# A change to a kernel

A Trainium2 kernel in raw Bass. Each change is traced through the code before it is run; then its result is given, and at the end why.

## The inputs

From the reference program:

~~~python
kernel_name = 'mk_gnn_preln_d4_gnn_r32_599a65'
~~~

The reference program's inputs, by name, type and shape:

~~~text
x: float32 [3125, 128]
src: int32 [50000]
dst: int32 [50000]
edge_attr_16: float32 [50000, 16]
edge_attr_20: float32 [50000, 20]
edge_attr_32: float32 [50000, 32]
edge_weight1: float32 [50000, 1]
L0_gnn_W_node: float32 [128, 128]
L0_gnn_fc1: float32 [32, 128]
L0_gnn_b1: float32 [128]
L0_gnn_fc2: float32 [128, 128]
L0_gnn_b2: float32 [128]
L0_gnn_fc3: float32 [128, 128]
L0_gnn_b3: float32 [128]
L0_gnn_W_sh: float32 [16, 128]
L0_gnn_aW1: float32 [160, 128]
L0_gnn_ab1: float32 [128]
L0_gnn_aW2: float32 [128, 128]
L0_gnn_ab2: float32 [128]
L0_gnn_aW3: float32 [128, 8]
L0_gnn_ab3: float32 [8]
L0_gnn_W_out: float32 [128, 128]
L1_gnn_W_ee: float32 [277, 128]
L1_gnn_b_ee: float32 [128]
L1_gnn_W_res: float32 [128, 128]
L1_gnn_b_res: float32 [128]
L1_gnn_Wq: float32 [3, 128, 384]
L1_gnn_bq: float32 [3, 384]
L1_gnn_Wk: float32 [3, 128, 384]
L1_gnn_bk: float32 [3, 384]
L1_gnn_Wv: float32 [3, 128, 384]
L1_gnn_bv: float32 [3, 384]
L1_gnn_We: float32 [3, 128, 384]
L1_gnn_be: float32 [3, 384]
L1_gnn_Ws: float32 [3, 128, 128]
L1_gnn_bs: float32 [3, 128]
L1_gnn_W_ctr: float32 [256, 128]
L1_gnn_b_ctr: float32 [128]
L2_gnn_W_self0: float32 [128, 128]
L2_gnn_W_neigh0: float32 [128, 128]
L2_gnn_b0: float32 [128]
L2_gnn_W_self1: float32 [128, 128]
L2_gnn_W_neigh1: float32 [128, 128]
L2_gnn_b1: float32 [128]
L3_gnn_W1: float32 [128, 256]
L3_gnn_b1: float32 [256]
L3_gnn_g1: float32 [256]
L3_gnn_be1: float32 [256]
L3_gnn_W2: float32 [256, 256]
L3_gnn_b2: float32 [256]
L3_gnn_g2: float32 [256]
L3_gnn_be2: float32 [256]
L3_gnn_W3: float32 [256, 128]
L3_gnn_b3: float32 [128]
L3_gnn_g3: float32 [128]
L3_gnn_be3: float32 [128]
~~~

## The kernel

This version passes the check below. Parts that the changes do not touch are left out, as marked.

~~~python
from contextlib import ExitStack, contextmanager
import concourse.bass as bass
from concourse import mybir
F32 = mybir.dt.float32
BF16 = mybir.dt.bfloat16
I32 = mybir.dt.int32
I16 = mybir.dt.int16
ALU = mybir.AluOpType
ACT = mybir.ActivationFunctionType
AX = mybir.AxisListType
RMAX = bass.bass_isa.ReduceOp.max
RADD = bass.bass_isa.ReduceOp.add
N, E, D, H = 3125, 50000, 128, 3
EA, SH, GEO, AH = 32, 16, 20, 8
WN = 42
NW = -(-N // WN)
NP = NW * WN
WH = WN * H
T = 6
S = 128 * T
V, HN, TH = 2, WN // 2, T // 2
HS, HW = S // V, HN * H
NV = NW * V
BM, NB = 3 * WN, NW // 3
CE = 512
NCU, NWU = 4, 3
NC = NCU * -(-E // (NCU * CE))
EP = NC * CE
EW = max(EP, E + S) + 256
# ... lines 30 to 32 left out
GQ = max(q for q in range(1, 7) if EW % q == 0)
NCOL, NCH = 450, 7
WC, NWC = 5, 15
CW = WC * WN
GK = GEO + 1
# ... lines 38 to 49 left out
class Steps:
    def __init__(self, sem, names, ahead=0):
        self.sem, self.per, self.ahead = sem, len(names), ahead
        self.at = {n: k + 1 for k, n in enumerate(names)}
    def of(self, turn, name):
        return (turn + self.ahead) * self.per + self.at[name]
    def prime(self, eng):
        eng.sem_inc(self.sem, self.ahead * self.per)
class Kit:
# ... lines 59 to 65 left out
        self.ps = ctx.enter_context(nc.psum_tensor("ps", [128, 8, 512], F32))
    def keep(self, name, shape, dt=F32):
        return self.ctx.enter_context(self.nc.sbuf_tensor(name, shape, dt))
    @contextmanager
    def phase(self, name):
# ... lines 71 to 73 left out
        def sem(what):
            used.append(sems.enter_context(nc.semaphore(f"{name}_{what}")))
            return used[-1]
        with ExitStack() as bufs:
            def sb(what, shape, dt=F32):
                return bufs.enter_context(nc.sbuf_tensor(f"{name}_{what}", shape, dt))
# ... lines 80 to 88 left out
def bc(ap, shape):
    return ap.to_broadcast(shape)
def prepare(k):
    nc, d = k.nc, k.dram
    k.ident = k.keep("ident", [128, 128])
# ... lines 94 to 97 left out
    k.iota_wn = k.keep("iota_wn", [128, WN])
# ... lines 99 to 102 left out
    k.dl = k.keep("dl_all", [128, NW, T])
    k.sd = k.keep("sd_all", [128, NW, 2 * T], I32)
    k.sd_in = k.ctx.enter_context(nc.semaphore("sd_all_in"))
    inside_in = k.ctx.enter_context(nc.semaphore("inside_in"))
# ... lines 107 to 116 left out
        first = sb("first", [128, 128])
# ... lines 118 to 125 left out
        at = sb("at", [128, 2])
# ... lines 127 to 134 left out
        x_in, dst_in, made, spread, pe_sums, dve = (
            sem(n) for n in ("x_in", "dst_in", "made", "spread", "pe_sums", "dve"))
# ... lines 137 to 238 left out
        at = sp.value_load(k.starts[0:1, bass.ds(w, 1)], min_val=0, max_val=E)
        sp.dma_start(k.sd[:, :, :].rearrange("p w c -> p (w c)")[:, bass.ds(w * (2 * TH), 2 * TH)],
                     k.dram["sd"][bass.ds(at, HS), :].rearrange("(p j) s -> p (j s)", j=TH)).then_inc(k.sd_in, 16)
def layer_norm(k, name, src, out, parts=1, relu=False, gain=None, shift=None, add=False, beside=None):
# ... lines 243 to 250 left out
        centred, squared, var_ok, std_ok, rec_ok, scaled, moved, stored, made = (
            sem(n) for n in ("centred", "squared", "var_ok", "std_ok", "rec_ok", "scaled", "moved", "stored", "made"))
# ... lines 253 to 255 left out
        last = gain is None and not add
# ... lines 257 to 378 left out
        rows = sb("rows", [BM, 4, width])
# ... lines 380 to 382 left out
        made, copied = sem("made"), sem("copied")
# ... lines 384 to 386 left out
            base = sb("base", [128, NW, V, TH])
# ... lines 388 to 436 left out
def edge_messages(k, a_all):
    nc, d = k.nc, k.dram
    U, V = NCU, NWU
    with k.phase("em") as (sb, sem, block, hop):
# ... lines 441 to 444 left out
        bias = sb("bias", [128, 4])
# ... lines 446 to 452 left out
        t1, t2, t3, msg = (sb(n, [128, 2, 4, D]) for n in ("t1", "t2", "t3", "msg"))
        w_in, zeroed, made = sem("w_in"), sem("zeroed"), sem("made")
        idx_in, feat_in = ([sem(f"{n}{u}") for u in range(U)] for n in ("idx_in", "feat_in"))
# ... lines 456 to 459 left out
        act_ = Steps(sem("act"), ["H1", "A1", "H2", "A2"], U)
        act_msg = Steps(sem("act_msg"), ["MSG"], U)
        gathered = Steps(sem("gathered"), ["GA"], U)
        dve_ = Steps(sem("dve"), ["A3", "TB", "TG", "TS"], U)
        HB, AB, SCALE, SHB, A3, ADJ = range(6)
        sd = sb("sd", [128, V, 2 * T], I32)
        base = sb("base", [128, 1])
        srcf, dl, near, blk, res, ok1, ok, key0, key = (sb(n, [128, V, T]) for n in
# ... lines 468 to 500 left out
        def _(sp):
            def load(c, u):
                sp.dma_start(idx[:, u, :], edges[bass.ds(c, 1), :, :].rearrange("c p q -> (c p) q")).then_inc(idx_in[u], 16)
                sp.wait_ge(late.sem, late.of(c - U, "SH"))
                sp.dma_start(feat[0:EA, u, :], d["ea32"][bass.ds(c, 1), :, :].rearrange("c p q -> (c p) q")).then_inc(feat_in[u], 16)
                sp.dma_start(feat[EA:EA + SH, u, :], d["sh16"][bass.ds(c, 1), :, :].rearrange("c p q -> (c p) q")).then_inc(feat_in[u], 16)
# ... lines 507 to 510 left out
            def load_window(w, v):
                at = sp.value_load(k.starts[0:1, bass.ds(w * 2, 1)], min_val=0, max_val=E)
                sp.wait_ge(keyed.sem, keyed.of(w - V, "DL"))
# ... lines 514 to 547 left out
        def _(pool):
# ... lines 549 to 555 left out
            with pool.Fori(0, NC // U) as i:
                for u in range(U):
# ... lines 558 to 562 left out
                    for j in range(4):
                        pool.indirect_dma_start(out=gs[:, u, j, :], out_offset=None, in_=d["rows0"],
                                                in_offset=bass.IndirectOffsetOnAxis(ap=idx[:, u, 2 * j:2 * j + 1], axis=0)
                                                ).then_inc(rows_in[u], 16)
                        pool.indirect_dma_start(out=gd[:, u, j, :], out_offset=None, in_=d["rows0d"],
                                                in_offset=bass.IndirectOffsetOnAxis(ap=idx[:, u, 2 * j + 1:2 * j + 2], axis=0)
                                                ).then_inc(rows_in[u], 16)
        @block.tensor
        def _(pe):
# ... lines 572 to 606 left out
            def turn(c, u, i, beside):
                begin(c, u, i)
                finish(c - 1, (u - 1) % U)
                middle(c, u)
                beside()
# ... lines 612 to 631 left out
        def _(act):
# ... lines 633 to 641 left out
            def turn(c, u, i, beside):
                layers(c, u)
                message(c - 1, (u - 1) % U, i if u else i - 1)
                beside()
# ... lines 646 to 661 left out
        def _(dve):
# ... lines 663 to 680 left out
            def turn(c, u, i, beside):
                ends(c, u, i)
                beside()
                finish(c - 1, (u - 1) % U)
# ... lines 685 to 724 left out
def edge_softmax(k, a_all):
    nc, d = k.nc, k.dram
    ns = NC * 4
    with k.phase("es") as (sb, sem, block, hop):
        part, most, total, inv = (sb(n, [128, AH]) for n in ("part", "most", "total", "inv"))
        part2 = sb("part2", [128, AH])
        dst = sb("dst", [128, ns], I32)
        pair = sb("pair", [128, ns, 2])
        dst_in, dst_ok, masked, dve, pooled, exped, out = (sem(n) for n in ("dst_in", "dst_ok", "masked", "dve", "pooled", "exped", "out"))
        flat = a_all[:, :, :, :].rearrange("p c j h -> p (c j) h")
        by_head = a_all[:, :, :, :].rearrange("p c j h -> p h (c j)")
        last = a_all[:, NC - NCU:NC, :, :].rearrange("p c j h -> p c (j h)")
        whole = bc
        @block.sync
        def _(sp):
# ... lines 740 to 744 left out
            sp.dma_start(d["pair"][0:EP, :].rearrange("(c p j) s -> p c (j s)", p=128, j=4),
                         pair[:, :, :].rearrange("p (c j) s -> p c (j s)", j=4)).then_inc(out, 16)
            sp.wait_ge(out, 16)
        @block.gpsimd
        def _(pool):
            pool.affine_select(out=last, in_=last, compare_op=ALU.is_ge, fill=-1e30,
                               base=(E - (NC - NCU) * CE) // 4 - 1, pattern=[[-CE // 4, NCU], [0, 4 * AH]], channel_multiplier=-1).then_inc(masked, 1)
# ... lines 752 to 756 left out
        def _(act):
            act.wait_ge(dve, 2)
            nc.scalar.activation(flat, flat, ACT.Exp).then_inc(exped, 1)
            act.wait_ge(dst_in, 16)
            nc.scalar.activation(pair[:, :, 1], dst[:, :], ACT.Copy).then_inc(dst_ok, 1)
        @block.vector
        def _(v):
            v.wait_ge(masked, 1)
            nc.vector.tensor_reduce(part[:, :], by_head, AX.X, ALU.max).then_inc(dve, 1)
            v.wait_ge(pooled, 1)
            nc.vector.tensor_tensor(flat, flat, whole(most[:, :].unsqueeze(1), [128, ns, AH]), ALU.subtract).then_inc(dve, 1)
            v.wait_ge(exped, 1)
            nc.vector.tensor_reduce(part2[:, :], by_head, AX.X, ALU.add).then_inc(dve, 1)
            v.wait_ge(pooled, 2)
            nc.vector.reciprocal(inv[:, :], total[:, :]).then_inc(dve, 1)
            v.wait_ge(dve, 4)
            nc.vector.tensor_scalar(part[:, :], inv[:, :], 1.0 / AH, None, ALU.mult).then_inc(dve, 1)
            v.wait_ge(dve, 5)
            nc.vector.tensor_tensor(flat, flat, whole(part[:, :].unsqueeze(1), [128, ns, AH]), ALU.mult).then_inc(dve, 1)
            v.wait_ge(dve, 6)
# ... lines 777 to 800 stand in the diff
            with sp.If(sp.value_load(k.fits[0:1, 0:1], min_val=0, max_val=1) == 1):
# ... lines 802 to 901 stand in the diff
        loads = []
        prog = []
        for p, ts in enumerate(terms):
            row = []
            for n, (src, feat) in enumerate(ts):
                w = sb(f"w{p}_{n}", [128, D])
                loads.append((w[:, :], src))
# ... lines 909 to 911 left out
        if bias is not None:
            bt = sb("bt", [128, parts])
            loads.append((bt[:, :], bias))
        w_in, summed, moved, stored = (sem(n) for n in ("w_in", "summed", "moved", "stored"))
        tmp = sb("tmp", [128, 2, NCOL])
        @block.sync
        def _(sp):
            k.clear_old(sp)
            for to, src in loads:
                sp.dma_start(to, src).then_inc(w_in, 16)
# ... lines 922 to 933 left out
        def _(dve):
            dve.wait_ge(w_in, 16 * len(loads))
            for n in range(NCH * parts):
# ... lines 937 to 939 left out
                src = k.ps[:, n % 4, 0:NCOL]
                if bt is None:
                    if add is None:
                        nc.vector.tensor_copy(outT[:, p, cols], src).then_inc(stored, 1)
                    else:
                        nc.vector.tensor_tensor(outT[:, p, cols], add[:, cols], src, ALU.add).then_inc(stored, 1)
# ... lines 946 to 953 left out
def geometry_parts(k, part):
    nc, d = k.nc, k.dram
    rows, size, pieces = GK * GQ, EW // GQ, 4
# ... lines 957 to 1003 left out
def attention_queries(k, l, x, wait_parts=False):
    nc, d = k.nc, k.dram
    U = 3
    with k.phase(f"aq{l}") as (sb, sem, block, hop):
# ... lines 1008 to 1021 left out
        act_ = Steps(sem("act"), [f"QK{h}" for h in range(H)] + ["HI0", "HI1"], U)
        dve_ = Steps(sem("dve"), ["REST0", "REST1", "MID", "LO"], U)
# ... lines 1024 to 1052 left out
        def _(pe):
# ... lines 1054 to 1058 left out
            def first(c):
# ... lines 1060 to 1088 left out
        def _(act):
# ... lines 1090 to 1092 left out
            def queries(c, u):
                act.wait_ge(pe_q, c + 1)
                for h in range(H):
                    nc.scalar.activation(q[:, u, h, :], k.ps[:, h // 2, (h % 2) * CW:(h % 2 + 1) * CW], ACT.Identity,
                                         bias=hb[:, 0, h:h + 1]).then_inc(act_q.sem, 1)
            def keys(c, u, i):
                act.wait_ge(out[u], i * outs + outs)
                for h in range(H):
                    act.wait_ge(pe_both, c * H + h + 1)
                    nc.scalar.activation(qt[:, u, :, :, h, :].rearrange("p w t n -> p t w n"),
                                         k.ps[:, 4 + h, 0:2 * CW].rearrange("p (t w n) -> p t w n", t=2, n=HN),
                                         ACT.Copy).then_inc(act_.sem, 1)
                act.wait_ge(pe_geo, c + 1)
                for n in range(2):
                    nc.scalar.activation(part[:, u, 0, :, heads[n], :].rearrange("p w h n -> p h w n"), geo_bank(n),
                                         ACT.Copy).then_inc(act_.sem, 1)
            queries(0, 0)
            with act.Fori(0, NWC // U - 1) as i:
# ... lines 1111 to 1119 left out
        def _(dve):
            for h in range(H):
                dve.wait_ge(mixed, h + 1)
                nc.vector.tensor_copy(eg[:, h, :], k.ps[:, h, 0:D + GK]).then_inc(mixed_c, 1)
            dve_.prime(dve)
            s = dve_.sem
            with dve.Fori(0, NWC // U) as i:
                for u in range(U):
                    c = U * i + u
                    for n in range(2):
                        dve.wait_ge(act_.sem, act_.of(c, f"HI{n}"))
                        nc.vector.tensor_tensor(rest[:, u, :, heads[n], :].rearrange("p w h n -> p h w n"), geo_bank(n),
                                                part[:, u, 0, :, heads[n], :].rearrange("p w h n -> p h w n"), ALU.subtract
                                                ).then_inc(s, 1)
                    dve.wait_ge(s, dve_.of(c, "REST1"))
                    nc.vector.tensor_copy(part[:, u, 1, :, :, :], rest[:, u, :, :, :]).then_inc(s, 1)
                    dve.wait_ge(s, dve_.of(c, "MID"))
                    nc.vector.tensor_tensor(part[:, u, 2, :, :, :], rest[:, u, :, :, :], part[:, u, 1, :, :, :],
                                            ALU.subtract).then_inc(s, 1)
def attention_windows(k, l):
# ... lines 1140 to 1151 stand in the diff
        y = sb("y", [128, U, T, F])
        sel = sb("sel", [128, U, T, HN], BF16)
        off = sb("off", [128, U, T, H, HN], BF16)
        yT = sb("yT", [D, U, 2, S])
        p = sb("p", [M, U, HS])
        pT = sb("pT", [128, U, TH, M])
# ... lines 1158 to 1164 stand in the diff
        weights_turned = Steps(sem("weights_turned"), ["PT"], U)
        summed = Steps(sem("summed"), ["AG"], U)
        yT_ok = Steps(sem("yT_ok"), ["T0", "T1", "T2"], U)
        pT_ok = Steps(sem("pT_ok"), ["P"], U)
        exped = Steps(sem("exped"), ["E"], U)
# ... lines 1170 to 1186 stand in the diff
                             d["qt"][bass.ds(w, 1), :, :, :].rearrange("w k t n -> (w k) (t n)")).then_inc(in_[u], 16)
                sp.dma_start(qs[:, u, :, :].rearrange("k v n -> k (v n)"),
                             d["qs"][bass.ds(w, 1), :, :].rearrange("w k n -> (w k) n")).then_inc(in_[u], 16)
            def store(w, u):
                sp.wait_ge(ag_ok.sem, ag_ok.of(w, "AG"))
                for v in range(V):
                    sp.dma_start(d["agr"][bass.ds(w, 1), v * HW:(v + 1) * HW, :].rearrange("w k n -> (w k) n"),
                                 agr[64 * v:64 * v + HW, u, :]).then_inc(out[u], 16)
            k.clear_old(sp)
            with sp.If(sp.value_load(k.fits[0:1, 0:1], min_val=0, max_val=1) == 1):
                for u in range(U):
                    load(u, u)
                with sp.Fori(0, NW // U - 1) as i:
                    for u in range(U):
                        w = U * i + u
                        load(w + U, u)
# ... lines 1203 to 1206 left out
                    sp.wait_ge(out[u], 32 * (NW // U + 1))
        @block.gpsimd
        def _(pool):
            with pool.If(pool.value_load(k.fits[0:1, 0:1], min_val=0, max_val=1) == 1):
                with pool.Fori(0, NW // U) as i:
                    for u in range(U):
# ... lines 1213 to 1223 stand in the diff
            def turn_features(w, u, i):
                pe.wait_ge(rows_in[u], (i + 1) * 16 * T + rows_base[u])
                pe.wait_ge(ready.sem, ready.of(w, "DX"))
                for n in range(3):
                    pe.wait_ge(yT_ok.sem, yT_ok.of(w - 1, f"T{n}"))
                    for q in range(4):
                        what, j = divmod(4 * n + q, T)
                        m = nc.tensor.transpose(k.ps[:, n, q * 128:(q + 1) * 128],
                                                y[:, u, j, what * D:(what + 1) * D], k.ident[:, :])
# ... lines 1233 to 1241 stand in the diff
                pe.wait_ge(ready.sem, ready.of(w, "OFF"))
                for j in range(TH):
                    for v in range(V):
                        nc.tensor.matmul(rows_(v)[:, j * 128:(j + 1) * 128],
                                         off[:, u, v * TH + j, :, :].rearrange("p h n -> p (h n)"), k.far[:, :],
                                         start=False, stop=False)
                pe.wait_ge(yT_ok.sem, yT_ok.of(w, "T2"))
                for t in range(2):
                    for v in range(V):
                        m = nc.tensor.matmul(rows_(v), qt[:, u, v, t, :], yT[:, u, t, v * HS:(v + 1) * HS],
                                             start=False, stop=t == 1)
                m.then_inc(scored.sem, 1)
            def turn_weights(w, u, i):
                pe.wait_ge(exped.sem, exped.of(w, "E"))
                pe.wait_ge(pT_ok.sem, pT_ok.of(w - 1, "P"))
                for j in range(TH):
                    m = nc.tensor.transpose(k.ps[:, TURN, j * M:(j + 1) * M], p[:, u, j * 128:(j + 1) * 128], k.ident[0:M, 0:M])
                m.then_inc(weights_turned.sem, 1)
            def sums(w, u, i):
                pe.wait_ge(pT_ok.sem, pT_ok.of(w, "P"))
                pe.wait_ge(ag_ok.sem, ag_ok.of(w - 1, "AG"))
                for j in range(TH):
                    for v in range(V):
# ... lines 1265 to 1288 stand in the diff
        def _(act):
            def copy_features(w, u, i):
                for n in range(3):
                    act.wait_ge(turned.sem, turned.of(w, f"T{n}"))
                    act.sem_inc(hop["act"], 1)
                    act.wait_ge(scored.sem, scored.of(w - U, "S"))
                    nc.scalar.activation(yT[:, u, :, :].rearrange("p t s -> p (t s)")[:, n * 512:(n + 1) * 512], k.ps[:, n, :],
                                         ACT.Copy).then_inc(yT_ok.sem, 1)
            def exponentials(w, u, i):
# ... lines 1298 to 1304 stand in the diff
                act.sem_inc(hop["act"], 1)
                act.wait_ge(summed.sem, summed.of(w - U, "AG"))
                nc.scalar.activation(pT[:, u, :, :].rearrange("p j m -> p (j m)"), k.ps[:, TURN, 0:TH * M], ACT.Copy).then_inc(pT_ok.sem, 1)
            def copy_sums(w, u, i):
                act.wait_ge(summed.sem, summed.of(w, "AG"))
                act.sem_inc(hop["act"], 1)
                act.wait_ge(out[u], (i + 1) * 32)
# ... lines 1312 to 1336 stand in the diff
        def _(dve):
            def weigh(w, u, i):
# ... lines 1339 to 1345 stand in the diff
                nc.vector.tensor_tensor(sel[:, u, :, :], bc(k.iota_wn[:, 0:HN].unsqueeze(1), [128, T, HN]),
                                        bc(k.dl[:, bass.ds(w, 1), :].rearrange("p w t -> p (w t)").unsqueeze(2), [128, T, HN]),
                                        ALU.is_equal).then_inc(s, 1)
                dve.wait_ge(s, ready.of(w, "SEL"))
                nc.vector.tensor_scalar(off[:, u, :, :, :], bc(sel[:, u, :, :].unsqueeze(2), [128, T, H, HN]), -1.0, None,
                                        ALU.add).then_inc(s, 1)
# ... lines 1352 to 1358 stand in the diff
                s = soft.sem
                dve.wait_ge(exped.sem, exped.of(w, "E"))
# ... lines 1361 to 1384 stand in the diff
    nc, d = k.nc, k.dram
    U = 3
    with k.phase(f"ao{l}") as (sb, sem, block, hop):
        wv = sb("wv", [D, H * D])
        we = sb("we", [D, H * D])
        w_eeT = sb("w_eeT", [D, 2 * D + GK + 1])
# ... lines 1391 to 1394 left out
        bias = sb("bias", [D, 1])
        ex = sb("ex", [D, H * D])
        eg = sb("eg", [GK, H * D])
# ... lines 1398 to 1401 left out
        ax, ad = (sb(n, [D, U, WC * V, H, HN]) for n in ("ax", "ad"))
        ag = sb("ag", [GK, U, WC * V, H, HN])
# ... lines 1404 to 1406 left out
        turned = Steps(sem("turned"), ["T0", "T1"], U)
        pe_ = Steps(sem("pe"), ["OUT"], U)
        act_ = Steps(sem("act"), ["AX0", "AD0", "AG0", "AX1", "AD1", "AG1"], U)
        dve_ = Steps(sem("dve"), ["OWN", "Y", "OUT"] + (["RELU"] if l else []), U)
# ... lines 1411 to 1415 left out
        def _(sp):
            k.clear_old(sp)
            for to, src in loads:
                sp.dma_start(to, src).then_inc(w_in, 16)
            sp.dma_start(has[:, :], d["deg"].partition_broadcast(128)).then_inc(deg_in, 16)
            with sp.Fori(0, NWC // U) as i:
                for u in range(U):
                    c = U * i + u
                    sp.wait_ge(pe_.sem, pe_.of(c - U, "OUT"))
# ... lines 1425 to 1532 left out
def attention_layers(k):
    nc, d = k.nc, k.dram
    with ExitStack() as l1:
# ... lines 1536 to 1552 left out
        dense(k, "ctr", k.xT[:, :].unsqueeze(1), [[(d["W_ctr"][0:D, :], h0[:, 0, :]), (d["W_ctr"][D:2 * D, :], x[:, 0, :])]],
              bias=d["b_ctr"], add=k.xT[:, :])
# ... lines 1555 to 1584 left out
def aggregate(k, name, h, out, scale, parts=1, loops=False, bias=None):
# ... lines 1586 to 1589 left out
    with k.phase(name) as (sb, sem, block, hop):
# ... lines 1591 to 1594 left out
        scaled, turned, hi_ok, rest_ok, mid_ok, lo_ok, summed, added, times_ok, stored = (
# ... lines 1596 to 1603 left out
        def windows(c):
            return min(AW, NW - c * AW)
# ... lines 1606 to 1656 left out
        def _(dve):
            with dve.If(dve.value_load(k.fits[0:1, 0:1], min_val=0, max_val=1) == 1):
# ... lines 1659 to 1684 left out
                for n, (c, p) in enumerate(chunks):
# ... lines 1686 to 1688 left out
                    sums = k.ps[:, 2 + n % 4, 0:size]
# ... lines 1690 to 1705 left out
def adjacency_layers(k):
    nc, d = k.nc, k.dram
    x3 = k.xT[:, :].unsqueeze(1)
    with ExitStack() as both:
# ... lines 1710 to 1712 left out
        with ExitStack() as l2:
            h, sums, h1 = (l2.enter_context(nc.sbuf_tensor(f"l2_{n}", [128, 1, NP], F32)) for n in ("h", "sums", "h1"))
# ... lines 1715 to 1719 left out
        with ExitStack() as l3:
            a, b = (l3.enter_context(nc.sbuf_tensor(f"l3_{n}", [128, 2, NP], F32)) for n in ("a", "b"))
            col = l3.enter_context(nc.sbuf_tensor("l3_col", [128, 10], F32))
            with k.phase("l3w") as (sb, sem, block, hop):
                w_in = sem("w_in")
                at = 0
# ... lines 1726 to 1747 left out
def general_sums(k, name, out, rows=None, weights=None, deg=None, h=None, scale=None, parts=1, loops=False, bias=None):
    nc, d = k.nc, k.dram
    with k.phase(name) as (sb, sem, block, hop):
        sd = sb("sd", [128, 2 * T], I32)
        pair = sb("pair", [128, T, 2])
        row = sb("row", [128, T, parts * D])
        bases = sb("bases", [128, NW])
        dl = sb("dl", [128, T])
        sel = sb("sel", [128, T, WN])
        wsel = sb("wsel", [128, T, WN])
# ... lines 1758 to 1761 left out
        bias_in, idx_in, made, table_ok, scaled, turned, copied, node_out, deg_in, ended = (sem(n) for n in (
            "bias_in", "idx_in", "made", "table_ok", "scaled", "turned", "copied", "node_out", "deg_in", "ended"))
        rows_in = k.general_rows.pop() if rows is None else None
        pe_ = Steps(sem("pe"), ["SUM"], 1)
        dve_ = Steps(sem("dve"), ["DL", "SEL", "WSEL", "ADD"] + (["DEG"] if deg is not None else []), 1)
        loaded = 16 * (1 + (weights is not None) + (rows is not None))
        last = dve_.per - 1
# ... lines 1769 to 1790 left out
                    sp.wait_ge(dve_.sem, dve_.of(NG * NW - 1, "DEG"))
# ... lines 1792 to 1828 left out
                        pe.wait_ge(dve_.sem, dve_.of(t, "WSEL"))
# ... lines 1830 to 1872 left out
                        dve.wait_ge(pe_.sem, pe_.of(t, "SUM"))
# ... lines 1874 to 1900 left out
    W = D if l == 0 else 2 * D
    JH = T // 2
    SCALE = float(D) ** -0.5
# ... lines 1904 to 1906 left out
        sd = sb("sd", [128, 2 * T], I32)
# ... lines 1908 to 1913 left out
        dl = sb("dl", [128, T])
        sel = sb("sel", [128, T, WN], BF16)
# ... lines 1916 to 1920 left out
        one, now = sb("one", [WH, 1]), sb("now", [WH, 1])
        agr = sb("agr", [WH, NW, SW])
        rows_in = k.general_rows.pop()
        made, out = sem("made"), sem("out")
        names = (["DL", "SEL", "OFF0", "OFF", "A", "B"], ["DL", "SEL", "OFF0", "OFF", "A", "B"], ["DL", "SEL", "OFF0", "OFF", "A", "B", "C"])
        ps_ = range(3)
        idx_in = [sem(f"idx_in{n}") for n in ps_]
        q_in = [sem(f"q_in{n}") for n in ps_]
        dx_ok = [Steps(sem(f"dx_ok{n}"), ["DX"], 1) for n in ps_]
        turned = [Steps(sem(f"turned{n}"), ["T0", "T1", "T2"], 1) for n in ps_]
        yT_ok = [Steps(sem(f"yT_ok{n}"), ["T0", "T1", "T2"], 1) for n in ps_]
        scored = [Steps(sem(f"scored{n}"), ["S"] + (["PT", "SUM"] if n == 2 else []), 1) for n in ps_]
        exped = [Steps(sem(f"exped{n}"), ["E"] + (["P0", "P1"] if n == 2 else []), 1) for n in ps_]
        dve_ = [Steps(sem(f"dve{n}"), names[n], 1) for n in ps_]
# ... lines 1935 to 2034 left out
                                act.wait_ge(scored[n].sem, scored[n].of(t, "S"))
# ... lines 2036 to 2071 left out
                                dve.wait_ge(scored[n].sem, scored[n].of(t, "S"))
# ... lines 2073 to 2077 left out
                                dve.wait_ge(exped[n].sem, exped[n].of(t, "E"))
# ... lines 2079 to 2083 left out
                                dve.wait_ge(scored[n].sem, scored[n].of(t, "SUM"))
# ... lines 2085 to 2097 left out
def gnn_kernel(nc, dram, out):
    with ExitStack() as ctx:
        k = Kit(nc, dram, ctx)
        prepare(k)
        with ExitStack() as l0:
# ... lines 2103 to 2109 left out
            with ExitStack() as l0a:
                a_all = l0a.enter_context(nc.sbuf_tensor("a_all", [128, NC, 4, AH], F32))
# ... lines 2112 to 2136 left out
    src = np.zeros(EW, np.int32)
# ... lines 2138 to 2184 left out
~~~

## The check

Each version is built for the chip and then run in the instruction-level simulator with its race detector on. The run must end, and the outputs must be finite and agree with the reference within bounds. A version can fail by a data race, a semaphore race, a deadlock, NaN or inf, wrong values, a read of memory that it has not written, or a refusal by the build. The simulator fills memory that was never written with NaN and refuses most reads of bytes that still belong to an earlier tile.

## Change 1, to the kernel above

~~~diff
--- before.py
+++ after.py
@@ -777,24 +777,22 @@
             nc.vector.tensor_reduce(pair[:, :, 0], flat, AX.X, ALU.add).then_inc(dve, 1)
 def window_sums(k, aggT):
     nc, d = k.nc, k.dram
-    U, LAG = 5, 2
-    R = 32 + HN
+    U = 5
     with k.phase("ws") as (sb, sem, block, hop):
-        pair = sb("pair", [128, U, V, TH, 2])
-        msg = sb("msg", [128, U, V, TH * D])
-        sel = sb("sel", [128, U, T, HN], BF16)
-        wsel = sb("wsel", [128, U, T, HN])
+        pair = sb("pair", [128, U, T, 2])
+        msg = sb("msg", [128, U, T * D])
+        base = sb("base", [128, 1])
+        dl = sb("dl", [128, U, T])
+        sel = sb("sel", [128, U, T, WN], BF16)
+        wsel = sb("wsel", [128, U, T, WN])
         one = sb("one", [128, 1], BF16)
-        rows = sb("rows", [R, U, D])
         deg = sb("deg", [1, NP])
-        made, cleared = sem("made"), sem("cleared")
-        in_ = [sem(f"in{u}") for u in range(U)]
+        made = sem("made")
+        pair_in, msg_in = ([sem(f"{n}{u}") for u in range(U)] for n in ("pair_in", "msg_in"))
         deg_out = sem("deg_out")
-        dve_ = Steps(sem("dve"), ["SEL", "WSEL"], U)
-        pe_ = Steps(sem("pe"), ["AGG", "DEG"], U)
-        act_ = Steps(sem("act"), ["ROWS", "DEG"], U)
-        turned = Steps(sem("turned"), ["TURN"], U)
-        moved = Steps(sem("moved"), ["AGG"], U)
+        dve_ = Steps(sem("dve"), ["DL", "SEL", "WSEL", "BASE"], U)
+        pe_ = Steps(sem("pe"), ["DEG", "AGG"], U)
+        act_ = Steps(sem("act"), ["DEG", "AGG"], U)
         @block.sync
         def _(sp):
             k.clear_old(sp)
@@ -802,100 +800,79 @@
                 with sp.Fori(0, NW // U) as i:
                     for u in range(U):
                         w = U * i + u
-                        sp.wait_ge(pe_.sem, pe_.of(w - U, "DEG"))
-                        for v in range(V):
-                            at = sp.value_load(k.starts[0:1, bass.ds(w * V + v, 1)], min_val=0, max_val=E)
-                            sp.dma_start(pair[:, u, v, :, :].rearrange("p j s -> p (j s)"),
-                                         d["pair"][bass.ds(at, HS), :].rearrange("(p j) s -> p (j s)", j=TH)).then_inc(in_[u], 16)
-                            sp.dma_start(msg[:, u, v, :], d["msg"][bass.ds(at, HS), :].rearrange("(p j) f -> p (j f)", j=TH)
-                                         ).then_inc(in_[u], 16)
+                        at = sp.value_load(k.starts[0:1, bass.ds(w * V, 1)], min_val=0, max_val=E)
+                        sp.wait_ge(pe_.sem, pe_.of(w - U, "AGG"))
+                        sp.dma_start(msg[:, u, :], d["msg"][bass.ds(at, S), :].rearrange("(p j) f -> p (j f)", j=T)).then_inc(msg_in[u], 16)
                 sp.wait_ge(act_.sem, act_.of(NW - 1, "DEG"))
                 sp.dma_start(d["deg"].unsqueeze(0), deg[:, :]).then_inc(deg_out, 16)
                 sp.wait_ge(deg_out, 16)
         @block.gpsimd
         def _(pool):
+            pool.memset(base[:, :], 0.0).then_inc(made, 1)
             pool.memset(one[:, :], 1.0).then_inc(made, 1)
         @block.vector
         def _(dve):
-            nc.vector.memset(k.ps[0:64, 0:U, 0:D], 0.0).then_inc(cleared, 1)
             with dve.If(dve.value_load(k.fits[0:1, 0:1], min_val=0, max_val=1) == 1):
                 dve_.prime(dve)
+                dve.wait_ge(made, 2)
                 s, of = dve_.sem, dve_.of
                 with dve.Fori(0, NW // U) as i:
                     for u in range(U):
                         w = U * i + u
-                        dve.wait_ge(pe_.sem, pe_.of(w - U, "DEG"))
-                        nc.vector.tensor_tensor(sel[:, u, :, :], bc(k.iota_wn[:, 0:HN].unsqueeze(1), [128, T, HN]),
-                                                bc(k.dl[:, bass.ds(w, 1), :].rearrange("p w t -> p (w t)").unsqueeze(2), [128, T, HN]),
-                                                ALU.is_equal).then_inc(s, 1)
+                        dve.wait_ge(pair_in[u], (i + 1) * 16)
+                        dve.wait_ge(s, of(w - 1, "BASE"))
+                        nc.vector.tensor_scalar(dl[:, u, :], pair[:, u, :, 1], base[:, 0:1],
+                                                None, ALU.subtract).then_inc(s, 1)
+                        dve.wait_ge(s, of(w, "DL"))
+                        nc.vector.tensor_tensor(sel[:, u, :, :], bc(k.iota_wn[:, :].unsqueeze(1), [128, T, WN]),
+                                                bc(dl[:, u, :].unsqueeze(2), [128, T, WN]), ALU.is_equal).then_inc(s, 1)
                         dve.wait_ge(s, of(w, "SEL"))
-                        dve.wait_ge(in_[u], (i + 1) * 64)
-                        nc.vector.tensor_tensor(wsel[:, u, :, :], sel[:, u, :, :],
-                                                bc(pair[:, u, :, :, 0:1].rearrange("p v j s -> p (v j) s"), [128, T, HN]),
+                        nc.vector.tensor_tensor(wsel[:, u, :, :], sel[:, u, :, :], bc(pair[:, u, :, 0:1], [128, T, WN]),
                                                 ALU.mult).then_inc(s, 1)
+                        nc.vector.tensor_scalar(base[:, :], base[:, :], float(WN), None, ALU.add).then_inc(s, 1)
         @block.tensor
         def _(pe):
-            def sums(w, u):
+            def sums(w, u, i):
+                pe.wait_ge(dve_.sem, dve_.of(w, "SEL"))
+                pe.wait_ge(act_.sem, act_.of(w - U, "AGG"))
+                for j in range(T):
+                    m = nc.tensor.matmul(k.ps[0:1, u, D:D + WN], one[:, :], sel[:, u, j, :], start=j == 0, stop=j == T - 1)
+                m.then_inc(pe_.sem, 1)
                 pe.wait_ge(dve_.sem, dve_.of(w, "WSEL"))
-                pe.wait_ge(act_.sem, act_.of(w - U, "DEG"))
-                for j in range(TH):
-                    for v in range(V):
-                        m = nc.tensor.matmul(k.ps[32 * v:32 * v + HN, u, 0:D], wsel[:, u, v * TH + j, :],
-                                             msg[:, u, v, j * D:(j + 1) * D], start=j == 0, stop=j == TH - 1)
+                pe.wait_ge(msg_in[u], (i + 1) * 16)
+                for j in range(T):
+                    m = nc.tensor.matmul(k.ps[:, u, 0:WN], msg[:, u, j * D:(j + 1) * D], wsel[:, u, j, :],
+                                         start=j == 0, stop=j == T - 1)
                 m.then_inc(pe_.sem, 1)
-                for j in range(TH):
-                    m = nc.tensor.matmul(k.ps[0:1, u, D:D + WN], one[:, :],
-                                         sel[:, u, :, :].rearrange("p (v j) n -> p j v n", v=V)[:, j, :, :],
-                                         start=j == 0, stop=j == TH - 1)
-                m.then_inc(pe_.sem, 1)
-            def turn(w, u):
-                pe.wait_ge(act_.sem, act_.of(w, "ROWS"))
-                pe.wait_ge(moved.sem, moved.of(w - 2, "AGG"))
-                pe.sem_inc(hop["pe"], 1)
-                nc.tensor.transpose(k.ps[:, U + u % 3, 0:R], rows[:, u, :], k.ident[0:R, 0:R]).then_inc(turned.sem, 1)
-            def windows(i, first=False):
-                for u in range(U):
-                    sums(U * i + u, u)
-                    if u >= LAG or not first:
-                        turn(U * i + u - LAG, (u - LAG) % U)
-            pe.wait_ge(cleared, 1)
-            pe.wait_ge(made, 1)
+            pe.wait_ge(made, 2)
             with pe.If(pe.value_load(k.fits[0:1, 0:1], min_val=0, max_val=1) == 1):
                 pe_.prime(pe)
-                turned.prime(pe)
-                windows(0, first=True)
-                with pe.Fori(1, NW // U) as i:
-                    windows(i)
-                for w in range(NW - LAG, NW):
-                    turn(w, w % U)
+                with pe.Fori(0, NW // U) as i:
+                    for u in range(U):
+                        sums(U * i + u, u, i)
         @block.scalar
         def _(act):
-            def copy(w, u):
-                act.wait_ge(pe_.sem, pe_.of(w, "DEG"))
-                act.wait_ge(turned.sem, turned.of(w - U, "TURN"))
+            def load(w, u):
+                at = act.value_load(k.starts[0:1, bass.ds(w * V, 1)], min_val=0, max_val=E)
+                act.wait_ge(pe_.sem, pe_.of(w - U, "AGG"))
+                act.dma_start(pair[:, u, :, :].rearrange("p j s -> p (j s)"),
+                              d["pair"][bass.ds(at, S), :].rearrange("(p j) s -> p (j s)", j=T)).then_inc(pair_in[u], 16)
+            def place(w, u):
+                act.wait_ge(pe_.sem, pe_.of(w, "AGG"))
                 act.sem_inc(hop["act"], 1)
-                nc.scalar.activation(rows[:, u, :], k.ps[0:R, u, 0:D], ACT.Copy).then_inc(act_.sem, 1)
                 nc.scalar.activation(deg[:, bass.ds(w * WN, WN)], k.ps[0:1, u, D:D + WN], ACT.Copy).then_inc(act_.sem, 1)
-            def place(w, u):
-                act.wait_ge(turned.sem, turned.of(w, "TURN"))
-                act.sem_inc(hop["act"], 1)
-                nc.scalar.activation(aggT[:, bass.ds(w * WN, WN)].rearrange("p (v n) -> p v n", v=V),
-                                     k.ps[:, U + u % 3, 0:64].rearrange("p (v n) -> p v n", v=V)[:, :, 0:HN],
-                                     ACT.Copy).then_inc(moved.sem, 1)
-            def windows(i, first=False):
-                for u in range(U):
-                    copy(U * i + u, u)
-                    if u >= LAG or not first:
-                        place(U * i + u - LAG, (u - LAG) % U)
+                nc.scalar.activation(aggT[:, bass.ds(w * WN, WN)], k.ps[:, u, 0:WN], ACT.Copy).then_inc(act_.sem, 1)
             with act.If(act.value_load(k.fits[0:1, 0:1], min_val=0, max_val=1) == 1):
                 act_.prime(act)
-                moved.prime(act)
-                windows(0, first=True)
-                with act.Fori(1, NW // U) as i:
-                    windows(i)
-                for w in range(NW - LAG, NW):
-                    place(w, w % U)
-                act.wait_ge(moved.sem, moved.of(NW - 1, "AGG"))
+                for u in range(U):
+                    load(u, u)
+                with act.Fori(0, NW // U - 1) as i:
+                    for u in range(U):
+                        place(U * i + u, u)
+                        load(U * i + u + U, u)
+                for u in range(U):
+                    place(NW - U + u, u)
+                act.wait_ge(act_.sem, act_.of(NW - 1, "AGG"))
 def dense(k, name, outT, terms, bias=None, relu=False, add=None, parts=1):
     nc = k.nc
     with k.phase(name) as (sb, sem, block, hop):
@@ -1140,12 +1117,12 @@
     nc, d = k.nc, k.dram
     U = 5
     W = D if l == 0 else 2 * D
-    F = W + GK if l else 2 * D + GK
+    F, G0 = 288, 2 * D
     M = 64 + HW
     SCALE = float(D) ** -0.5
     table = d[f"lrows{l}"]
     with k.phase(f"aw{l}") as (sb, sem, block, hop):
-        sd = sb("sd", [128, U, 2 * T], I32)
+        src = sb("src", [128, U, T], I32)
         geoS = sb("geoS", [KS, U, S], BF16)
         qt = sb("qt", [D, U, V, 2, HW])
         qs = sb("qs", [KS, U, V, HW], BF16)
@@ -1158,7 +1135,8 @@
         mx, neg, den, den3, inv = (sb(n, [M, U]) for n in ("mx", "neg", "den", "den3", "inv"))
         agr = sb("agr", [M, U, SW])
         cleared = sem("cleared")
-        idx_in, in_, out = ([sem(f"{n}{u}") for u in range(U)] for n in ("idx_in", "in", "out"))
+        in_, out = ([sem(f"{n}{u}") for u in range(U)] for n in ("in", "out"))
+        indexed = Steps(sem("indexed"), ["SRC"], U)
         rows_in, rows_base = k.rows_in, list(k.rows_base)
         turned = Steps(sem("turned"), ["T0", "T1", "T2"], U)
         scored = Steps(sem("scored"), ["S"], U)
@@ -1170,17 +1148,14 @@
         ag_ok = Steps(sem("ag_ok"), ["AG"], U)
         ready = Steps(sem("ready"), ["DX", "SEL", "OFF"], U)
         soft = Steps(sem("soft"), ["MAX", "NEG", "DEN", "INV"], U)
-        SCORE, TURN, SUM = 3, 5, 7
+        SCORE, TURN, SUM = (3, 4, 3, 4, 6), 5, 7
         @block.sync
         def _(sp):
             def load(w, u):
                 at = [sp.value_load(k.starts[0:1, bass.ds(w * V + v, 1)], min_val=0, max_val=E) for v in range(V)]
                 sp.wait_ge(summed.sem, summed.of(w - U, "AG"))
                 for v in range(V):
-                    sp.dma_start(sd[:, u, 2 * TH * v:2 * TH * (v + 1)],
-                                 d["sd"][bass.ds(at[v], HS), :].rearrange("(p j) s -> p (j s)", j=TH)).then_inc(idx_in[u], 16)
-                for v in range(V):
-                    sp.dma_start(y[:, u, TH * v:TH * (v + 1), F - GK:F],
+                    sp.dma_start(y[:, u, TH * v:TH * (v + 1), G0:G0 + GK],
                                  d["geo"][bass.ds(at[v], HS), :].rearrange("(p j) f -> p j f", j=TH)).then_inc(in_[u], 16)
                     sp.dma_start(geoS[:, u, v * HS:(v + 1) * HS], d["geoS"][:, bass.ds(at[v], HS)]).then_inc(in_[u], 16)
                 sp.dma_start(qt[:, u, :, :, :].rearrange("k v t n -> k (v t n)"),
@@ -1213,11 +1188,11 @@
                         w = U * i + u
                         pool.wait_ge(summed.sem, summed.of(w - U, "AG"))
                         pool.sem_inc(hop["pool"], 1)
-                        pool.wait_ge(idx_in[u], (i + 1) * 32)
+                        pool.wait_ge(indexed.sem, indexed.of(w, "SRC"))
                         pool.sem_inc(hop["pool"], 1)
                         for j in range(T):
                             pool.indirect_dma_start(out=y[:, u, j, 0:W], out_offset=None, in_=table,
-                                                    in_offset=bass.IndirectOffsetOnAxis(ap=sd[:, u, 2 * j:2 * j + 1], axis=0)
+                                                    in_offset=bass.IndirectOffsetOnAxis(ap=src[:, u, j:j + 1], axis=0)
                                                     ).then_inc(rows_in[u], 16)
         @block.tensor
         def _(pe):
@@ -1233,9 +1208,9 @@
                     m.then_inc(turned.sem, 1)
             def scores(w, u, i):
                 pe.wait_ge(in_[u], (i + 1) * 96)
-                pe.wait_ge(exped.sem, exped.of(w - 1, "E"))
+                pe.wait_ge(exped.sem, exped.of(w - 1 if u == 0 else w - 2, "E"))
                 def rows_(v):
-                    return k.ps[64 * v:64 * v + HW, SCORE, 0:HS]
+                    return k.ps[64 * v:64 * v + HW, SCORE[u], 0:HS]
                 for v in range(V):
                     nc.tensor.matmul(rows_(v), qs[:, u, v, :],
                                      geoS[:, u, v * HS:(v + 1) * HS].rearrange("f (p j) -> f j p", j=TH), start=True, stop=False)
@@ -1265,24 +1240,27 @@
                         m = nc.tensor.matmul(k.ps[64 * v:64 * v + HW, SUM, 0:SW], pT[:, u, j, 64 * v:64 * v + HW],
                                              y[:, u, v * TH + j, 0:SW], start=j == 0, stop=j == TH - 1)
                 m.then_inc(summed.sem, 1)
-            def turn(w, u, i):
+            def turn(w, u, i, first=False, last=False):
                 before = (w - 1, (u - 1) % U, i if u else i - 1)
-                turn_features(w, u, i)
-                turn_weights(*before)
                 scores(w, u, i)
-                sums(*before)
-            pe.wait_ge(cleared, 2)
+                if not first:
+                    turn_weights(*before)
+                if not last:
+                    turn_features(w + 1, (u + 1) % U, i if u < U - 1 else i + 1)
+                if not first:
+                    sums(*before)
+            pe.wait_ge(cleared, 4)
             with pe.If(pe.value_load(k.fits[0:1, 0:1], min_val=0, max_val=1) == 1):
                 for s in (turned, scored, weights_turned, summed):
                     s.prime(pe)
                 turn_features(0, 0, 0)
-                scores(0, 0, 0)
+                turn(0, 0, 0, first=True)
                 with pe.Fori(0, NW // U - 1) as i:
                     for u in range(1, U):
                         turn(U * i + u, u, i)
                     turn(U * i + U, 0, i + 1)
                 for u in range(1, U):
-                    turn(NW - U + u, u, NW // U - 1)
+                    turn(NW - U + u, u, NW // U - 1, last=u == U - 1)
                 turn_weights(NW - 1, U - 1, NW // U - 1)
                 sums(NW - 1, U - 1, NW // U - 1)
         @block.scalar
@@ -1298,7 +1276,7 @@
                 act.wait_ge(soft.sem, soft.of(w, "NEG"))
                 act.sem_inc(hop["act"], 1)
                 act.wait_ge(weights_turned.sem, weights_turned.of(w - U, "PT"))
-                nc.scalar.activation(p[:, u, :], k.ps[0:M, SCORE, 0:HS], ACT.Exp, bias=neg[:, u:u + 1], scale=SCALE,
+                nc.scalar.activation(p[:, u, :], k.ps[0:M, SCORE[u], 0:HS], ACT.Exp, bias=neg[:, u:u + 1], scale=SCALE,
                                      accum_out=den[:, u:u + 1]).then_inc(exped.sem, 1)
             def copy_weights(w, u, i):
                 act.wait_ge(weights_turned.sem, weights_turned.of(w, "PT"))
@@ -1312,25 +1290,28 @@
                 act.wait_ge(soft.sem, soft.of(w, "INV"))
                 act.sem_inc(hop["act"], 1)
                 nc.scalar.activation(agr[:, u, :], k.ps[0:M, SUM, 0:SW], ACT.Copy, scale=inv[:, u:u + 1]).then_inc(ag_ok.sem, 1)
-            def turn(w, u, i):
+            def turn(w, u, i, first=False, last=False):
                 before = (w - 1, (u - 1) % U, i if u else i - 1)
-                copy_features(w, u, i)
-                copy_weights(*before)
+                if not first:
+                    copy_weights(*before)
+                if not last:
+                    copy_features(w + 1, (u + 1) % U, i if u < U - 1 else i + 1)
                 exponentials(w, u, i)
-                copy_sums(*before)
+                if not first:
+                    copy_sums(*before)
             with act.If(act.value_load(k.fits[0:1, 0:1], min_val=0, max_val=1) == 1):
                 for s in (yT_ok, pT_ok, exped, ag_ok):
                     s.prime(act)
                 for u in range(U):
                     act.sem_inc(out[u], 32)
                 copy_features(0, 0, 0)
-                exponentials(0, 0, 0)
+                turn(0, 0, 0, first=True)
                 with act.Fori(0, NW // U - 1) as i:
                     for u in range(1, U):
                         turn(U * i + u, u, i)
                     turn(U * i + U, 0, i + 1)
                 for u in range(1, U):
-                    turn(NW - U + u, u, NW // U - 1)
+                    turn(NW - U + u, u, NW // U - 1, last=u == U - 1)
                 copy_weights(NW - 1, U - 1, NW // U - 1)
                 copy_sums(NW - 1, U - 1, NW // U - 1)
         @block.vector
@@ -1339,7 +1320,7 @@
                 dve.wait_ge(rows_in[u], (i + 1) * 16 * T + rows_base[u])
                 dve.wait_ge(in_[u], (i + 1) * 96)
                 dve.wait_ge(summed.sem, summed.of(w - U, "AG"))
-                nc.vector.tensor_tensor(y[:, u, :, D:2 * D], y[:, u, :, W - D:W], bc(y[:, u, :, F - GK:F - GK + 1], [128, T, D]),
+                nc.vector.tensor_tensor(y[:, u, :, D:2 * D], y[:, u, :, W - D:W], bc(y[:, u, :, G0:G0 + 1], [128, T, D]),
                                         ALU.mult).then_inc(ready.sem, 1)
             def mask(w, u, i):
                 s = ready.sem
@@ -1352,7 +1333,7 @@
             def maximum(w, u, i):
                 s = soft.sem
                 dve.wait_ge(scored.sem, scored.of(w, "S"))
-                nc.vector.tensor_reduce(mx[:, u:u + 1], k.ps[0:M, SCORE, 0:HS], AX.X, ALU.max).then_inc(s, 1)
+                nc.vector.tensor_reduce(mx[:, u:u + 1], k.ps[0:M, SCORE[u], 0:HS], AX.X, ALU.max).then_inc(s, 1)
                 dve.wait_ge(s, soft.of(w, "MAX"))
                 nc.vector.tensor_scalar(neg[:, u:u + 1], mx[:, u:u + 1], FLOOR, -SCALE, ALU.max, ALU.mult).then_inc(s, 1)
             def denominator(w, u, i):
@@ -1361,24 +1342,37 @@
                 nc.vector.tensor_scalar(den3[:, u:u + 1], den[:, u:u + 1], 1e-16, float(H), ALU.add, ALU.mult).then_inc(s, 1)
                 dve.wait_ge(s, soft.of(w, "DEN"))
                 nc.vector.reciprocal(inv[:, u:u + 1], den3[:, u:u + 1]).then_inc(s, 1)
-            def turn(w, u, i, more=True):
+            def indices(w, u):
+                nc.vector.tensor_copy(src[:, u, :].unsqueeze(1), k.sd[:, bass.ds(w, 1), :].rearrange("p w (t s) -> p w t s", s=2)[:, :, :, 0]
+                                      ).then_inc(indexed.sem, 1)
+            def turn(w, u, i, first=False, last=False, more=True):
+                if more:
+                    indices(w + U - 1, (u - 1) % U)
+                if not last:
+                    after = (w + 1, (u + 1) % U, i if u < U - 1 else i + 1)
+                    weigh(*after)
+                    mask(*after)
+                if not first:
+                    denominator(w - 1, (u - 1) % U, i if u else i - 1)
                 maximum(w, u, i)
-                if more:
-                    weigh(w + 1, (u + 1) % U, i if u < U - 1 else i + 1)
-                    mask(w + 1, (u + 1) % U, i if u < U - 1 else i + 1)
-                denominator(w, u, i)
-            nc.vector.memset(k.ps[32:64, SCORE, :], 0.0).then_inc(cleared, 1)
-            nc.vector.memset(k.ps[32:64, SUM, :], 0.0).then_inc(cleared, 1)
+            for bank in sorted(set(SCORE)) + [SUM]:
+                nc.vector.memset(k.ps[32:64, bank, :], 0.0).then_inc(cleared, 1)
             with dve.If(dve.value_load(k.fits[0:1, 0:1], min_val=0, max_val=1) == 1):
                 ready.prime(dve)
                 soft.prime(dve)
+                indexed.prime(dve)
+                for u in range(U - 1):
+                    indices(u, u)
                 weigh(0, 0, 0)
                 mask(0, 0, 0)
+                turn(0, 0, 0, first=True)
                 with dve.Fori(0, NW // U - 1) as i:
-                    for u in range(U):
+                    for u in range(1, U):
                         turn(U * i + u, u, i)
-                for u in range(U):
-                    turn(NW - U + u, u, NW // U - 1, more=u < U - 1)
+                    turn(U * i + U, 0, i + 1)
+                for u in range(1, U):
+                    turn(NW - U + u, u, NW // U - 1, last=u == U - 1, more=False)
+                denominator(NW - 1, U - 1, NW // U - 1)
         for u in range(U):
             k.rows_base[u] += NW // U * 16 * T
 def attention_outputs(k, l, h0, x, outT):
~~~

### Trace

1. Hunks in order.
- `window_sums` buffers: `pair` becomes [128,5,6,2], `msg` [128,5,768], `sel`/`wsel` widen from 21 to 42 columns, and `base` and `dl` are new. `rows`, `cleared`, `turned`, `moved` and `in_` go. `pair_in` and `msg_in` come, and the step names change.
- `window_sums` engines: one 768-row load per window, `msg` on SP and `pair` on ACT. Features are summed straight into [128,42] of bank u, degree into columns 128:170 of that bank.
- `attention_windows`: `F` is 288, geometry sits at `G0` = 256, and `sd` gives way to `src`/`indexed` fed from `k.sd`. `SCORE` becomes (3,4,3,4,6), four memsets raise `cleared`, and the turns are reordered on PE, ACT and DVE.

2. Sizes. NW = 75, so NW // U = 15. HW = 63 and M = 127. NC = 100 and EP = 51200, so a read of 768 rows from at most E = 50000 ends at 50768. `edge_softmax` stores `pair` for rows 0:EP, and column 1 is written by `nc.scalar.activation(pair[:, :, 1], dst[:, :], ACT.Copy)`. The value of the padded destinations is in unprinted lines. Their weights are exp of -1e30 less the maximum, zero, so they add nothing to features.

3. Does one 768-row read cover a window and match its selection? The two old halves had 384 rows each, both under `fits`, and the second half starts where the first ends, so a fitting window has at most 768 rows. Row p*6+j lands at `pair[p,u,j]` and at `msg[p,u,j*128:...]`, the same j. `dl` = destination - 42w. Edges of the next window give 42 or more and match nothing in `iota_wn`. The matmul has `msg` as stationary [128,128] and `wsel` as moving [128,42], both fp32, so it gives features by nodes, which is `aggT`'s layout without a transpose.

4. `window_sums` DVE counts. Prime is 5*4 = 20. At w = 0, `of(-1, "BASE")` = 4*4+4 = 20, met. DL makes 21, SEL 22, WSEL 23, BASE 24; at w = 1 the wait is 24. At w = 74 the wait is 78*4+4+... with turn 73+5 = 78, giving 316; 20 + 74*4 = 316. BASE overwrites `base` only after SEL's wait on DL, so the reader has finished.

5. Is a rewrite of `sel[:, u]` ordered after PE's read, now that DVE has no wait on `pe_`? At w = 5, DVE waits `pair_in[0]` >= 32. That load was issued after ACT's `act.wait_ge(pe_.sem, pe_.of(w - U, "AGG"))`, and AGG of window 0 follows its DEG in PE order, so both matmul groups reading the slot are over. The chain runs PE, ACT, DMA, DVE and closes. `pair` itself is safe likewise, since AGG waits for WSEL. `msg` is reloaded by SP after the same AGG.

6. `pair_in[u]` and `msg_in[u]`: each slot has only one DMA in flight, because the next waits for an AGG that needed the previous. So (i+1)*16 can be met by one set of increments only.

7. PSUM of `window_sums`. DEG's group ends before AGG's first `start=True` in the same bank. The Trainium skill's PSUM page says that this clears bits of the bank and quadrants, not data, so columns 128:170 keep the degree. Two open groups never coexist. ACT's two copies wait for AGG, and PE's next write of bank u waits for `act_.of(w - U, "AGG")`, the second of the two, matching the order in `place`. No other engine touches the bank.

8. ACT's loop: loads 0..4, then 14 trips of place and load reach load 74, then place 70..74. Each load waits for an AGG that the preceding `place` waited for, so no cycle arises. `made` reaches 2 and both DVE and PE wait for 2.

9. Space. `window_sums` gains 1260 + 2520 + 120 + 4 and loses 2560: about 1.3 KiB. `attention_windows` gains 5*6*11*4 = 1320 for `y` (the old F was 277 for every layer), less 120. The growth is small and the totals cannot be formed.

10. Are columns 277:288 of `y` read unwritten? Gathers fill 0:W, weigh fills 128:256, geometry fills 256:277. Transposes read 0:256. `sums` reads 0:`SW`, defined in an unprinted line and not altered; the old `y` had 277 columns, so it could reach no further.

11. Index source. The printed load of `k.sd` places half-window h at column h*6 of flattened `k.sd`, so within window w, column 2t is the source of t = 3v+j. `indices` takes exactly column 0 of each pair, [128,1,6] on both sides. `k.sd` is kept for the whole kernel; the wait on `k.sd_in` is in unprinted lines, so only its place cannot be shown.

12. Counts of `indexed`: prime 5, window 0 needs 6. Indices 0..3 precede the turns, turn 0 makes 4, and turn 70, in trip 13, makes 74. Turn w rewrites the slot of window w-1. Could its gather still read it? DVE's `weigh(w - 1)`, in turn w-2, waited for that window's full `rows_in`, so the offsets have been consumed.

13. Score banks. Slot 0 uses bank 3, last used by slot 2 (w-3); it waits exped w-1. Slot 1 uses bank 4, last by w-3, and waits w-2. Slots 2 and 3 reuse banks of w-2 and wait exactly for w-2. Slot 4 has bank 6 alone. At w = 0 the wait is `of(-1, "E")` = 5, the prime. ACT's exp waits for NEG, after DVE's maximum, so one wait covers both readers.

14. Row 63 of M = 127 is written by no matmul. The memset of 32:64 covers banks 3, 4, 6 and 7, four increments, and PE waits `cleared` 4.

15. Deadlock by turns. PE at w: scores w, weights w-1, features w+1, sums w-1. ACT: pT w-1, features w+1, exp w, sums w-1. DVE: indices w+4, weigh and mask w+1, denominator w-1, maximum w. Scores w need yT w and OFF w, from turn w-1. Maximum w needs scores w. Weigh w+1 needs the gather of w+1, which needs sums w-4 and indices from turn w-3. Exp w needs NEG w. Features w+1 on PE need DX w+1 and yT w. Scores at slot 0 need exp w-1, which ACT's turn w-1 finishes from maximum w-1. Every edge points back.

16. Step order on DVE: MAX0, NEG0, then turn 1 gives DEN0, INV0, MAX1, NEG1, so `soft` keeps its per-turn order; denominator 74 follows the loops. `ready` runs DX, SEL, OFF likewise. `inv[:, u]` is rewritten after a weigh that waited for sums w-3, which required `ag_ok` of w-4, past the w-5 reader.

17. Ends: PE, ACT and DVE all reach w = 74 with `last`, and PE and ACT then finish weights and sums of 74. The i passed to features is i+1 at slot 4, agreeing with `in_` at (i+1)*96, six DMAs per load.

18. Weighing: no fault was found. The riskiest new access is `src[:, u, :]` rewritten ahead of its gather and `sel` rewritten with no direct PE wait; they close on `dve.wait_ge(rows_in[u], ...)` and on the ACT wait before the `pair` DMA. The remaining doubt lies in unprinted lines: `k.sd_in`'s wait, and total space. The forecast is a pass.

Verdict before the run: it passes the check (chance of passing: 86 in 100).

### Result

The version passed the check. It also gave the right result on a Trainium2 chip.

## Why change 1 passed

A near version failed with a data race:

~~~text
PsumBankConflict: PSUM bank conflict (core 0): Activation READ(ps) and the earlier PE WRITE(ps) both use PSUM bank 0, partitions 0-31, and nothing orders them: the earlier instruction is PE instruction #3405 and engine Activation is only synchronized with PE instructions through #3399.
Prior Instruction I-3623 :  PE Matmult out=[dt.float32@ps_set:[[4096, 128], [1, 42]]] in=[dt.float32@ws_wsel_set+210:[[1260, 128], [1, 42]], dt.float32@ws_msg_set+640:[[3840, 128], [1, 128]]] start_tensor_calc=False stop_tensor_calc=True tile_size=(128, 128) tile_position=(0, 0)  update:S[ws_pe]++1
[cut]
~~~

From that version to this one:

~~~diff
--- before.py
+++ after.py
@@ -859,9 +859,7 @@
                               d["pair"][bass.ds(at, S), :].rearrange("(p j) s -> p (j s)", j=T)).then_inc(pair_in[u], 16)
             def place(w, u):
-                act.wait_ge(pe_.sem, pe_.of(w, "DEG"))
+                act.wait_ge(pe_.sem, pe_.of(w, "AGG"))
                 act.sem_inc(hop["act"], 1)
                 nc.scalar.activation(deg[:, bass.ds(w * WN, WN)], k.ps[0:1, u, D:D + WN], ACT.Copy).then_inc(act_.sem, 1)
-                act.wait_ge(pe_.sem, pe_.of(w, "AGG"))
-                act.sem_inc(hop["act"], 1)
                 nc.scalar.activation(aggT[:, bass.ds(w * WN, WN)], k.ps[:, u, 0:WN], ACT.Copy).then_inc(act_.sem, 1)
             with act.If(act.value_load(k.fits[0:1, 0:1], min_val=0, max_val=1) == 1):
~~~

The place where this could most easily break is the bank that two PE groups share. `k.ps[0:1, u, D:D + WN]` (degree) and `k.ps[:, u, 0:WN]` (features) are both in bank u, and `sums` runs DEG first, then AGG. `place` keeps it right: `act.wait_ge(pe_.sem, pe_.of(w, "AGG"))` stands before both copies, so ACT touches bank u only when both groups are done. PE returns to the bank after `act_.of(w - U, "AGG")`, the second copy.

The near version waited for `"DEG"`, copied the degree, and only then waited for `"AGG"`. Its message names an Activation READ against a PE WRITE in bank 0, partitions 0-31. The PE write has offsets 640 = 5*128 in `msg` and 210 = 5*42 in `wsel`, so it is the j = 5 matmul of AGG in slot 0. ACT was synchronized through #3399 and the write is #3405, six apart, which is T = 6; #3399 is then very likely the last DEG matmul, and the reader the `deg` copy.

The rule, from the Trainium skill's PSUM page and the message alike: accesses by two engines to one bank and quadrant must be ordered even at disjoint columns. The page says such a collision on the chip raises an error and can return wrong data; for the near version that is not run.

The trace in hindsight. Step 7 decided it: "ACT's two copies wait for AGG", with PE's return gated by the second copy. Step 16's reason for `inv` does not hold at the end: for windows 73 and 74 no weigh waits for sums w-3, since `last` skips it, and there `dve.wait_ge(exped.sem, exped.of(w, "E"))` covers the reader, because ACT issues the `copy_sums` of w-5 before the exponentials of w. Recounted: the BASE wait at w = 74 is 78*4+4 = 316, met by 20+74*4; loads end at 5*13+4+5 = 74; the score banks' last users are w-3, w-3, w-2, w-2 and, for slot 4, w-5. Step 18 named `src` and `sel` as the riskiest access, though the shared bank of step 7 is where the near version broke. Step 3 (that the second half starts where the first ends, and what `fits` guarantees) and step 10's `SW` rested on left-out lines, as did `k.sd_in`'s wait and total space. The simulator pass and the correct chip run settle the last two for this input.

To carry over. When two matmul groups share a PSUM bank and quadrant, another engine copies the first group's result, and PE does not wait for that copy before the next group, check that the copy waits for the last group written there, not only for the group whose columns it reads.
